# A change to a kernel

A Trainium2 kernel in raw Bass. Each change is traced through the code before it is run; then its result is given, and at the end why.

## The kernel

This version passes the check below. Parts that the changes do not touch are left out, as marked.

~~~python
from contextlib import ExitStack
import concourse.bass as bass
from concourse import mybir
F32 = mybir.dt.float32
I32 = mybir.dt.int32
BF16 = mybir.dt.bfloat16
F16 = mybir.dt.float16
ALU = mybir.AluOpType
ACT = mybir.ActivationFunctionType
X_AXIS = mybir.AxisListType.X
BIG = 1.0e30
TINY = 1.0e-30
# ... lines 13 to 15 left out
class Count:
    def __init__(self, n=0):
        self.n = n
        self.reg = None
        self.per = 0
    def up(self, k=1):
        self.n += k
        return self.at()
    def at(self, ahead=0):
        if self.reg is None:
            return self.n + ahead
        return self.reg * self.per + (self.n + ahead)
    def enter(self, reg, per):
        self.reg, self.per, self.first = reg, per, self.n
    def leave(self, turns):
        assert self.n - self.first == self.per, (self.n - self.first, self.per)
        self.n = self.first + self.per * turns
        self.reg = None
def gnn_kernel(nc, x, src, dst, edge_attr, W_gat, attn_l, attn_r, W_ih, W_hh, b_ih, b_hh,
               lambda_max, cheb_W, cheb_b, src_W, src_b, dst_W, dst_b, attn, weight, beta, out):
    N, D = x.shape
    E = src.shape[0]
    H = attn_l.shape[0]
    P = 128
    NP = 125
    J = N // NP
    T = E // NP
    L = 25
    CH = T // L
    TURNS = (CH - 3) // 2
    HG = D + 1
    C0 = H * HG + H
    C1 = HG + 1
# ... lines 49 to 53 left out
    YROW = CELLS * CELLS * CORNERS * D
# ... lines 55 to 59 left out
    GROUPS = [range(g, min(g + GT, J)) for g in range(0, J, GT)]
    MID = N // 2
    assert MID <= 2048
    BANK = 512
# ... lines 64 to 69 stand in the diff
            return ctx.enter_context(nc.sbuf_tensor(name, shape, dt))
        def sem(name):
            return ctx.enter_context(nc.semaphore(name))
        def dram(name, shape, dt=F32):
            return nc.dram_tensor(name, shape, dt, kind="Internal").ap()
        tab0_dram = dram("tab0_dram", (N, W0))
        tab_cheb_dram = [dram("tab_cheb0_dram", (N, D)), dram("tab_cheb1_dram", (N, D))]
        tab_fsrc_dram = dram("tab_fsrc_dram", (N, D))
# ... lines 78 to 83 stand in the diff
        starts32_dram = dram("starts32_dram", (P * T, D))
        scan0_dram = dram("scan0_dram", (P * T, C0))
# ... lines 86 to 88 left out
        fence = sb("fence", [P, 2])
        same = sb("same", [NP, T])
        ident = sb("ident", [P, P])
        ones = sb("ones", [P, P])
# ... lines 93 to 100 left out
        node_f = sb("node_f", [NP, J])
# ... lines 102 to 111 left out
        rows = sb("rows", [P, 2, L * W0])
        scan = sb("scan", [P, 2, L * C0])
        edges_d = sb("edges_d", [P, T * D])
# ... lines 115 to 125 left out
        small = sb("small", [NP, 4, H])
        X = sb("X", [NP, J, D])
# ... lines 128 to 134 stand in the diff
        work2 = sb("work2", [NP, J, D])
# ... lines 136 to 146 stand in the diff
        w_lr = sb("w_lr", [D, 2 * H])
# ... lines 148 to 152 left out
        w_x = sb("w_x", [D + 1, P])
# ... lines 154 to 159 left out
        ps = ctx.enter_context(nc.psum_tensor("ps", [P, 8, 512], F32))
        consts_made = sem("consts_made")
# ... lines 162 to 164 left out
        weights_loaded = sem("weights_loaded")
        starts_cleared = sem("starts_cleared")
        vec_done = sem("vec_done")
# ... lines 168 to 173 left out
        vec_for_sync = sem("vec_for_sync")
# ... lines 175 to 183 left out
        local_in = sem("local_in")
# ... lines 185 to 190 stand in the diff
        chunk_scanned = sem("chunk_scanned")
        rows_turned = sem("rows_turned")
        scan_stored = [sem("scan_stored0"), sem("scan_stored1")]
        slot_in = [sem(f"slot_in{c}") for c in range(SLOTS)]
        slot_idx_in = [sem(f"slot_idx_in{c}") for c in range(SLOTS)]
# ... lines 196 to 203 left out
        src_grid = src.rearrange("(p t) -> p t", t=T)
# ... lines 205 to 208 left out
        def chunks(eng, counts, step, between=None):
            before = [c.n for c, per in counts]
            step(0, 0, 0)
            step(1, 1, L)
            if between:
                between()
            counts = [(c, c.n - n if per is None else per) for (c, per), n in zip(counts, before)]
            with eng.Fori(0, TURNS) as turn:
                for c, per in counts:
                    c.enter(turn, per)
                step(2, 0, turn * (2 * L) + 2 * L)
                step(3, 1, turn * (2 * L) + 3 * L)
            for c, per in counts:
                c.leave(TURNS)
            step(CH - 1, 0, (CH - 1) * L)
        PASSES = {
            "gat": (tab0_dram, W0, scan0_dram, C0, H),
            "cheb0": (tab_cheb_dram[0], D, scanD_dram, D, 0),
            "cheb1": (tab_cheb_dram[1], D, scanD_dram, D, 0),
            "gatv2": (tab_fsrc_dram, D, scan1_dram, C1, 1),
# ... lines 229 to 234 stand in the diff
            z = [free[:, b * C * L:(b + 1) * C * L].rearrange("p (c t) -> p c t", t=L) for b in range(2)]
# ... lines 236 to 238 left out
        at = 2 * LS * YROW
# ... lines 240 to 253 left out
        with nc.Block() as block:
            @block.sync
            def _(sp):
# ... lines 257 to 263 stand in the diff
                    (att_lr[:, 0, :], attn_l.rearrange("h f -> (h f)").partition_broadcast(D)),
                    (att_lr[:, 1, :], attn_r.rearrange("h f -> (h f)").partition_broadcast(D)),
# ... lines 266 to 289 left out
                for a in range(0, T * D, 2 * L * C0):
                    sp.dma_start(flat[:, a:a + 2 * L * C0], whole).then_inc(starts_cleared, SLOT)
                def store_table(a, t):
                    sp.wait_ge(vec_for_sync, vec_sync.up())
                    sp.dma_start(nodes(a), t).then_inc(table_stored, SLOT)
                def load_edges(a, width, lots):
# ... lines 296 to 301 stand in the diff
                    def step(k, b, t0):
# ... lines 303 to 322 stand in the diff
                store_table(tab_cheb_dram[1], tabf[0:NP, 0:J * D])
                run_pass("cheb1")
# ... lines 325 to 360 left out
            def _(pool):
# ... lines 362 to 364 left out
                fences = Count()
# ... lines 366 to 369 left out
                pool.memset(first_i[:, :], 0).then_inc(consts_made, 1)
                pool.memset(end_i[:, :], 0).then_inc(consts_made, 1)
                pool.memset(start_i[:, :], int(SKIP)).then_inc(consts_made, 1)
                pool.memset(mend_get_i[:, :], 0).then_inc(consts_made, 1)
                pool.memset(mend_put_i[:, :], int(SKIP)).then_inc(consts_made, 1)
# ... lines 375 to 383 stand in the diff
                    (before_pq, ALU.is_gt, 0, 1, -1),
                    (shift, ALU.is_equal, 1, 1, -1),
                ]:
                    pool.affine_select(t[:, :], ones[:, :], [[st, P]], op, 0.0, base=base,
                                       channel_multiplier=cm).then_inc(consts_made, 1)
# ... lines 389 to 397 left out
                def run_pass(name):
                    table, width, scan_dram, C, heads = PASSES[name]
                    n = ORDER.index(name)
                    def step(k, b, t0):
                        pool.wait_ge(idx_in[b], loaded[b].up(SLOT))
                        if k >= 2:
                            pool.wait_ge(rows_used, used.up())
                        if fences.n:
                            pool.wait_ge(fence_done, fences.at())
# ... lines 407 to 413 stand in the diff
                    for b in range(2):
                        pool.wait_ge(scan_stored[b], stored[b].up(SLOT * ((CH + 1 - b) // 2)))
# ... lines 416 to 434 left out
                pool.wait_ge(vec_for_sync, 5)
                scatter_starts(starts32_dram, D)
# ... lines 437 to 442 stand in the diff
                slots_used = Count()
# ... lines 444 to 450 left out
                with pool.Fori(0, CH - 1) as turn:
# ... lines 452 to 464 stand in the diff
                gather(first_row[:, 0:D], tab_xn_dram, first_i[:, 0:1], first_in)
                run_pass("agnn")
            @block.tensor
            def _(pe):
                operand, group, copied = Count(), Count(), Count()
                def in_groups(product, groups=GROUPS):
                    for tiles in groups:
                        n = group.n
                        if n >= 2:
                            pe.wait_ge(group_copied, n - 1)
                        for a, j in enumerate(tiles):
                            ins = product(ps[:, n % 2, :], a, j)
                        ins.then_inc(group_in_psum, 1)
                        group.up()
                def all_copied():
# ... lines 480 to 487 stand in the diff
# ... lines 488 to 490 left out
                    for h in range(heads):
                        ins = pe.matmul(ps[0:NP, 6, h * NP:(h + 1) * NP], ones[0:NP, 0:NP], diag[:, h, :],
# ... lines 493 to 495 left out
                    for h in range(heads):
                        ins = pe.transpose(ps[0:NP, 7, h * NP:(h + 1) * NP], cross[:, h * NP:(h + 1) * NP],
# ... lines 498 to 505 left out
                def sum_into_sources():
                    hot, act_hot, part = Count(), Count(), Count()
                    def turn_of(begin, end):
                        for c in range(SLOTS):
                            pe.wait_ge(parts_ready, part.up())
                            for t in range(LS):
# ... lines 512 to 515 left out
                                for at in range(0, N, BANK):
                                    n = min(BANK, N - at)
                                    ins = pe.matmul(ps[0:3 * D, at // BANK, 0:n], parts[:, c, t, :],
# ... lines 519 to 522 left out
                    with pe.Fori(0, CH - 2) as turn:
                        part.enter(turn, SLOTS)
                        act_hot.enter(turn, len(ACT_HOT))
                        hot.enter(turn, L - len(ACT_HOT))
                        turn_of(False, False)
# ... lines 528 to 538 stand in the diff
                pe.wait_ge(vec_for_pe, operand.up())
# ... lines 540 to 556 left out
                in_groups(lambda bank, a, j: pe.transpose(bank[:, a * NP:(a + 1) * NP], aggn[:, j, :],
                                                          ident[0:NP, 0:NP]))
# ... lines 559 to 565 stand in the diff
                mend("cheb1")
# ... lines 567 to 570 left out
                in_groups(lambda bank, a, j: pe.matmul(bank[0:D, a * NP:(a + 1) * NP], w_cheb[:, :],
# ... lines 572 to 578 stand in the diff
                in_groups(lambda bank, a, j: pe.transpose(bank[0:D, a * NP:(a + 1) * NP], X[:, j, :],
# ... lines 580 to 591 left out
            def _(act):
                group, arg, value = Count(), Count(), Count()
                def copy_groups(place, source, func=ACT.Copy, groups=GROUPS):
                    for tiles in groups:
                        bank = ps[:, group.n % 2, :]
# ... lines 597 to 603 left out
                def columns(tiles):
# ... lines 605 to 610 stand in the diff
                        act.wait_ge(scan_stored[b], stored[b].at())
# ... lines 612 to 615 left out
                def softmax_pass(name):
# ... lines 617 to 623 stand in the diff
                            keep.rearrange("p (h g) t -> p h g t", g=HG)[:, :, :, 1:L],
                            rw[:, b, 0, 0:heads, 1:L].unsqueeze(2).broadcast_to([NP, heads, HG, L - 1]),
                            ACT.Copy).then_inc(keep_ready, 1)
                        to, of, maxima = turn_rows(k, b, C, z[b])
# ... lines 628 to 640 stand in the diff
                        nc.scalar.activation(keep[:, :, 1:L],
                                             samec[:, b, 1:L].unsqueeze(1).broadcast_to([NP, D, L - 1]),
                                             ACT.Copy).then_inc(act_for_vec, 1)
# ... lines 644 to 651 stand in the diff
                apply(ACT.Sqrt, nodew[:, 4, :])
# ... lines 653 to 671 left out
                for j in range(J):
# ... lines 673 to 678 left out
                    for v in range(CELLS):
                        for a in range(2):
                            ins = nc.scalar.activation(
                                to[:, v, :, a, :].rearrange("p u (b c) -> p u b c", b=2),
                                made_[:, a:a + CELLS, v:v + 2, :], ACT.Copy)
                    ins.then_inc(group_copied, 1)
# ... lines 685 to 690 stand in the diff
                            if (c, t) not in ACT_HOT:
                                continue
                            if half.n:
                                act.wait_ge(act_onehot_ready, half.at())
# ... lines 695 to 715 left out
            def _(vec):
# ... lines 717 to 726 left out
                def settle():
                    vec.wait_ge(vec_done, own.up())
# ... lines 729 to 734 left out
                vec.memset(smallT[D:D + 1, :], 1.0)
# ... lines 736 to 742 stand in the diff
                vec.tensor_copy(base_f[:, :], base_i[0:NP, :])
                vec.tensor_copy(ends[:, 1:2], dst_i[:, T - 1:T]).then_inc(vec_done, 1)
                settle()
                for i in range(2):
                    ins = vec.tensor_scalar(diag[:, i, :], ident[0:NP, 0:NP], ends[:, i:i + 1], None, ALU.mult)
# ... lines 748 to 754 stand in the diff
                vec.tensor_copy(w_ihT[:, :], ps[:, 2, 0:3 * D])
                for h in range(H):
                    ins = vec.tensor_copy(w_gatBD[h * D:(h + 1) * D, h * D:(h + 1) * D],
                                          ps[h * D:(h + 1) * D, 2, 3 * D:4 * D])
                ins.then_inc(vec_for_pe, 1)
# ... lines 760 to 789 left out
                settle()
# ... lines 791 to 796 stand in the diff
                vec.tensor_copy(tab[0:NP, :, 0:D], X[:, :, :])
                vec.tensor_copy(scat[0:NP, :, 0:H], lr[:, :, H:2 * H])
                vec.tensor_copy(tab[0:NP, :, D:W0], lr).then_inc(vec_for_sync, 1)
                flat = work[:, :, :].rearrange("p j c -> p (j c)")[:, 0:T]
                vec.tensor_scalar(flat, dst_i[:, :], ends[:, 0:1], None, ALU.is_equal).then_inc(vec_done, 1)
# ... lines 802 to 840 left out
                def fill_edges(width, at, filled=vec_done):
# ... lines 842 to 844 left out
                    vec.tensor_copy(ed[:, 0, :], first_row[0:NP, at:at + width]).then_inc(vec_done, 1)
                    settle()
                    for c in range(width):
                        ins = vec.tensor_tensor_scan(ed[:, :, c], same[:, :], ed[:, :, c], 0.0, ALU.mult, ALU.add)
# ... lines 849 to 854 stand in the diff
# ... lines 855 to 862 left out
                def softmax_pass(name, logits):
                    table, width, scan_dram, C, heads = PASSES[name]
                    z, keep, n = scan_views(name)
# ... lines 866 to 872 stand in the diff
                        for h in range(heads):
                            ins = vec.tensor_tensor_scan(mrun[:, b, h, 1:L + 1], brk[:, :], logit[:, h, :],
                                                         mrun[:, 1 - b, h, L:L + 1], ALU.add, ALU.max)
                        ins.then_inc(vec_done, 1)
                        settle()
                        m_now, m_before = mrun[:, b, 0:heads, 1:L + 1], mrun[:, b, 0:heads, 0:L]
                        vec.tensor_tensor(rw[:, b, 1, 0:heads, :], logit[:, 0:heads, :], m_now, ALU.subtract)
                        vec.tensor_tensor(rw[:, b, 0, 0:heads, :], m_before, m_now, ALU.subtract).then_inc(vec_done, 1)
                        settle()
                        vec.tensor_tensor(rw[:, b, 0, 0:heads, :], rw[:, b, 0, 0:heads, :],
                                          brk[:, :].unsqueeze(1).broadcast_to([NP, heads, L]), ALU.add)\
                            .then_inc(vec_for_act, 1)
                        zh = z[b].rearrange("p (h g) t -> p h g t", g=HG)
                        vec.wait_ge(act_for_vec, act_n.up())
                        w = rw[:, b, 1, 0:heads, :]
                        vec.tensor_tensor(zh[:, :, 0:D, :], w.unsqueeze(2).broadcast_to([NP, heads, D, L]),
                                          r[:, :, 0:D].rearrange("p t f -> p f t").unsqueeze(1)
                                          .broadcast_to([NP, heads, D, L]), ALU.mult).then_inc(rows_used, 1)
                        vec.tensor_copy(zh[:, :, D, :], w).then_inc(vec_done, 1)
                        settle()
                        used.up()
                        if scanned.n:
                            vec.wait_ge(chunk_scanned, scanned.at())
                        for h in range(heads):
                            one_head = slice(h * HG, (h + 1) * HG)
                            ins = vec.scalar_tensor_tensor(z[b][:, one_head, 0], z[1 - b][:, one_head, L - 1],
                                                           rw[:, b, 0, h, 0:1], z[b][:, one_head, 0],
                                                           ALU.mult, ALU.add)
                        ins.then_inc(vec_done, 1)
# ... lines 902 to 909 stand in the diff
                    ins.then_inc(vec_for_pe, 1)
# ... lines 911 to 949 left out
                def sum_pass(name):
                    z, keep, n = scan_views(name)
                    start_scans(name)
# ... lines 953 to 967 stand in the diff
                    a = agg[0:NP, :, 0:heads * HG].rearrange("p j (h g) -> p j h g", g=HG)
# ... lines 969 to 997 left out
# ... lines 998 to 1003 stand in the diff
                    vec.tensor_tensor(logit[:, :, :], r[:, :, D:D + H].rearrange("p t h -> p h t"), ed, ALU.add)\
# ... lines 1005 to 1034 left out
                settle()
# ... lines 1036 to 1041 stand in the diff
                settle()
                vec.scalar_tensor_tensor(aggn[:, :, D:2 * D], work[:, :, :], scal[:, 3:4], work2[:, :, :],
                                         ALU.mult, ALU.add).then_inc(vec_done, 1)
# ... lines 1045 to 1050 stand in the diff
                vec.scalar_tensor_tensor(work2[:, :, :], aggn[:, :, D:2 * D], scal[:, 6:7], X[:, :, :],
                                         ALU.mult, ALU.subtract).then_inc(vec_done, 1)
                settle()
                vec.scalar_tensor_tensor(aggn[:, :, 2 * D:3 * D], work[:, :, :], scal[:, 5:6], work2[:, :, :],
                                         ALU.mult, ALU.add).then_inc(vec_for_pe, 1)
# ... lines 1056 to 1061 stand in the diff
                    vec.tensor_tensor(prod[:, :, :], r, ed, ALU.add).then_inc(vec_done, 1)
# ... lines 1063 to 1111 left out
                def spline_turn(t0, first):
# ... lines 1113 to 1119 left out
                    for c in range(SLOTS):
# ... lines 1121 to 1140 left out
                        for t in range(LS):
# ... lines 1142 to 1146 left out
                            if not first or c:
                                vec.wait_ge(onehot_used, hot_used.at())
                            vec.tensor_scalar(hots[t], nodes16[:, :], srcc[:, c, t:t + 1], None, ALU.is_equal)\
# ... lines 1150 to 1155 stand in the diff
                        [(c, SLOT * LS) for c in slot_n]
# ... lines 1157 to 1178 left out
                vec.tensor_tensor(scat[0:NP, :, :], X[:, :, :], over(per_node(RN), D), ALU.mult)\
                    .then_inc(vec_for_sync, 1)
                vec.wait_ge(vec_for_sync, 7)
                vec.tensor_tensor(work[:, :, :], scat[0:NP, :, :], scat[0:NP, :, :], ALU.mult).then_inc(vec_done, 1)
                settle()
# ... lines 1184 to 1189 stand in the diff
                    vec.tensor_tensor(prod[:, :, :], r[:, :, 0:D], ed, ALU.mult).then_inc(vec_done, 1)
# ... lines 1191 to 1241 left out
    shape = inputs["x"].shape
# ... lines 1243 to 1246 left out
~~~

## The check

Each version is built for the chip and then run in the instruction-level simulator with its race detector on. The run must end, and the outputs must be finite and agree with the reference within bounds. A version can fail by a data race, a semaphore race, a deadlock, NaN or inf, wrong values, a read of memory that it has not written, or a refusal by the build. The simulator fills memory that was never written with NaN and refuses most reads of bytes that still belong to an earlier tile.

## Change 1, to the kernel above

~~~diff
--- before.py
+++ after.py
@@ -64,6 +64,9 @@
     LS = 5
     SLOTS = L // LS
     ACT_HOT = [(c, t) for c in range(SLOTS) for t in range(LS) if t == 4]
+    PG = 4
+    PE_COLS = 2 * PG
+    DMA_COLS = L - PE_COLS
     SLOT = 16
     with ExitStack() as ctx:
         def sb(name, shape, dt=F32):
@@ -78,6 +81,7 @@
         tab_fdst_dram = dram("tab_fdst_dram", (N, D))
         tab_y_dram = dram("tab_y_dram", (N * CELLS * CELLS, CORNERS * D))
         cell_dram = dram("cell_dram", (E,), I32)
+        srcT_dram = dram("srcT_dram", (T, NP), F16)
         tab_x3_dram = dram("tab_x3_dram", (N, HG))
         tab_xn_dram = dram("tab_xn_dram", (N, D))
         starts4_dram = dram("starts4_dram", (P * T, H))
@@ -128,7 +132,7 @@
         agg = sb("agg", [P, J, C0])
         aggn = sb("aggn", [NP, J, P])
         bigT = sb("bigT", [P, J * NP])
-        smallT = sb("smallT", [D + 1, J * NP])
+        smallT = sb("smallT", [P, J * NP])
         tab = sb("tab", [P, J, W0])
         scat = sb("scat", [P, J, D])
         work = sb("work", [NP, J, D])
@@ -136,11 +140,14 @@
         rden = sb("rden", [NP, J, H])
         first_row = sb("first_row", [P, W0])
         attr = sb("attr", [NP, T, 2])
-        src_i = sb("src_i", [NP, T], I32)
         src_f = sb("src_f", [NP, T])
         srcc = sb("srcc", [NP, SLOTS, LS])
         srcc_neg = sb("srcc_neg", [NP, SLOTS, LS])
         nodes16 = sb("nodes16", [NP, N], F16)
+        node_c = sb("node_c", [NP, J])
+        src16 = sb("src16", [P, 2, PE_COLS * NP], F16)
+        three = sb("three", [P, 2, PG * NP], BF16)
+        stacks = sb("stacks", [P, D + HG + D + H], BF16)
         stack3 = sb("stack3", [3 * D, D])
         w_gat = sb("w_gat", [D, P])
         att_lr = sb("att_lr", [D, 2, P])
@@ -185,6 +192,17 @@
         agg_in = sem("agg_in")
         idx_in = [sem("idx_in0"), sem("idx_in1")]
         rows_in = [sem("rows_in0"), sem("rows_in1")]
+        srcT_made = sem("srcT_made")
+        srcT_turned = sem("srcT_turned")
+        srcT_ready = sem("srcT_ready")
+        srcT_stored = sem("srcT_stored")
+        src16_in = [sem("src16_in0"), sem("src16_in1")]
+        source_hots_ready = sem("source_hots_ready")
+        parts_gathered = sem("parts_gathered")
+        parts_copied = sem("parts_copied")
+        rows_gathered = sem("rows_gathered")
+        rows_filled = sem("rows_filled")
+        nodes16_made = sem("nodes16_made")
         fence_done = sem("fence_done")
         rows_used = sem("rows_used")
         keep_ready = sem("keep_ready")
@@ -229,6 +247,25 @@
             "agnn": (tab_x3_dram, HG, scan1_dram, C1, 1),
         }
         ORDER = list(PASSES)
+        GATHERED = {name: HG if name == "agnn" else D + H if name == "gat" else D for name in PASSES}
+        STACKS = {D: stacks[0:3 * D, 0:D], HG: stacks[0:3 * HG, D:D + HG],
+                  D + H: stacks[0:3 * (D + H), D + HG:2 * D + HG + H]}
+        def table_parts(name):
+            w = GATHERED[name]
+            return nodes16[:, :].bitcast(BF16)[:, 0:J * 3 * w].rearrange("p (j c) -> p j c", j=J)
+        def flat2(t):
+            return t[0:NP, :, :].rearrange("p a b -> p (a b)")
+        def source_hots(name):
+            if name == "gat":
+                lots = [flat2(agg), flat2(aggn), bigT[0:NP, :], edges_d[0:NP, T * H + 3 * H * HG * L:],
+                        flat2(work), flat2(work2)]
+            elif name in ("cheb0", "cheb1"):
+                lots = [edges_d[0:NP, :]]
+            else:
+                lots = [flat2(agg), flat2(aggn), smallT[0:NP, :], scan[0:NP, 0, L * C1:], scan[0:NP, 1, L * C1:]]
+            n = PG * NP
+            cut = [a.bitcast(BF16)[:, i * n:(i + 1) * n] for a in lots for i in range(2 * a.shape[1] // n)]
+            return cut[0:J], cut[J:2 * J]
         def scan_views(name):
             C = max(PASSES[name][4], 0) * HG or D
             free = edges_d[0:NP, T * H:] if name == "gat" else bigT[0:NP, :]
@@ -257,7 +294,7 @@
                 vec_sync, scanned = Count(), Count()
                 gathered = [Count(), Count()]
                 sp.dma_start(dst_i[:, :], dst_grid).then_inc(graph_loaded, SLOT)
-                sp.dma_start(src_i[:, :], src_grid).then_inc(weights_loaded, SLOT)
+                sp.dma_start(src_f[:, :].bitcast(I32), src_grid).then_inc(weights_loaded, SLOT)
                 sp.dma_start(X[:, :, :].rearrange("p j c -> p (j c)"), nodes(x)).then_inc(x_loaded, SLOT)
                 for t, a in [
                     (w_gat[:, :], W_gat),
@@ -296,6 +333,7 @@
                     sp.wait_ge(scattered, lots * SLOT)
                     sp.dma_start(edges_d[:, 0:T * width], a.rearrange("(p t) c -> p (t c)", t=T))\
                         .then_inc(edges_in, SLOT)
+                hots_n = Count()
                 def run_pass(name, between=None):
                     table, width, scan_dram, C, heads = PASSES[name]
                     grid = scan_dram.rearrange("(p t) c -> p (t c)", t=T)
@@ -303,20 +341,32 @@
                         if gathered[b].n or k >= 2:
                             sp.wait_ge(rows_in[b], gathered[b].at())
                         sp.dma_start(idx[0:NP, b, :], src_grid[:, bass.ds(t0, L)]).then_inc(idx_in[b], SLOT)
-                        gathered[b].up(SLOT * L)
+                        gathered[b].up(SLOT * DMA_COLS)
+                        if hots_n.n and k == 0:
+                            sp.wait_ge(source_hots_ready, hots_n.at())
+                        if k >= 2:
+                            sp.wait_ge(source_hots_ready, hots_n.at(-2))
+                        hots_n.up(2)
+                        sp.dma_start(src16[0:NP, b, :], srcT_dram[bass.ds(t0 + DMA_COLS, PE_COLS), :]
+                                     .rearrange("t p -> (t p)").partition_broadcast(NP)).then_inc(src16_in[b], SLOT)
                         if k >= 2:
                             store(b, t0 - 2 * L)
                     def store(b, t0):
                         sp.wait_ge(rows_turned, scanned.up())
                         sp.dma_start(grid[:, bass.ds(t0 * C, L * C)], scan[:, b, 0:L * C])\
                             .then_inc(scan_stored[b], SLOT)
-                    chunks(sp, [(gathered[0], SLOT * L), (gathered[1], SLOT * L), (scanned, 2)], step,
+                    chunks(sp, [(gathered[0], None), (gathered[1], None), (scanned, 2), (hots_n, 4)], step,
                            between)
                     store(1, (CH - 2) * L)
                     store(0, (CH - 1) * L)
                 tabf = tab[:, :, :].rearrange("p j c -> p (j c)")
                 scatf = scat[:, :, :].rearrange("p j c -> p (j c)")
+                sp.wait_ge(srcT_ready, 1)
+                TP = T // 5
+                sp.dma_start(srcT_dram.rearrange("(i t) p -> t i p", t=TP),
+                             src16[0:TP, 0, 0:5 * NP].rearrange("t (i p) -> t i p", i=5)).then_inc(srcT_stored, SLOT)
                 store_table(tab0_dram, tabf[0:NP, :])
+                sp.wait_ge(srcT_stored, SLOT)
                 run_pass("gat", lambda: load_edges(starts4_dram, H, J))
                 store_table(tab_cheb_dram[0], tabf[0:NP, 0:J * D])
                 run_pass("cheb0")
@@ -375,9 +425,7 @@
                 pool.memset(idx[:, :, :], 0).then_inc(consts_made, 1)
                 pool.iota(node_i[:, :], [[1, J]], base=0, channel_multiplier=J).then_inc(consts_made, 1)
                 pool.iota(base_i[:, :], [[1, 1]], base=0, channel_multiplier=T).then_inc(consts_made, 1)
-                pool.iota(nodes16[:, :], [[1, N]], base=-MID, channel_multiplier=0,
-                          allow_small_or_imprecise_dtypes=True).then_inc(consts_made, 1)
-                pool.wait_ge(consts_made, 11)
+                pool.wait_ge(consts_made, 10)
                 for t, op, base, cm, st in [
                     (ident, ALU.is_equal, 0, 1, -1),
                     (before_qp, ALU.is_gt, 0, -1, 1),
@@ -407,7 +455,7 @@
                         pool.tensor_tensor(fence[:, b:b + 1], ones[:, 0:1], ones[:, 1:2], ALU.add)\
                             .then_inc(fence_done, 1)
                         fences.up()
-                        for t in range(L):
+                        for t in range(DMA_COLS):
                             gather(rows[:, b, t * width:(t + 1) * width], table, idx[:, b, t:t + 1], rows_in[b])
                     chunks(pool, [(loaded[0], SLOT), (loaded[1], SLOT), (used, 2), (fences, 2)], step)
                     used.up(2)
@@ -437,6 +485,8 @@
                 pool.wait_ge(table_stored, tables.up(2 * SLOT))
                 gather(first_row[:, 0:D], tab_fdst_dram, first_i[:, 0:1], first_in)
                 run_pass("gatv2")
+                pool.iota(nodes16[:, :], [[1, N]], base=-MID, channel_multiplier=0,
+                          allow_small_or_imprecise_dtypes=True).then_inc(nodes16_made, 1)
                 for b in range(2):
                     pool.wait_ge(products_stored[b], SLOT * ((J // LS + 1 - b) // 2))
                 idx_n = [Count() for c in range(SLOTS)]
@@ -452,13 +502,19 @@
                     for c in idx_n:
                         c.enter(turn, SLOT)
                     slots_used.enter(turn, SLOTS)
+                    fences.enter(turn, SLOTS)
                     for c in range(SLOTS):
                         pool.wait_ge(slot_idx_in[c], idx_n[c].up(SLOT))
                         pool.wait_ge(slot_used, slots_used.up())
+                        pool.wait_ge(fence_done, fences.at())
+                        pool.tensor_tensor(fence[:, 0:1], ones[:, 0:1], ones[:, 1:2], ALU.add)\
+                            .then_inc(fence_done, 1)
+                        fences.up()
                         gather_slot(c)
                 for c in idx_n:
                     c.leave(CH - 1)
                 slots_used.leave(CH - 1)
+                fences.leave(CH - 1)
                 pool.wait_ge(vec_for_sync, 7)
                 scatter_starts(starts32_dram, D)
                 pool.wait_ge(table_stored, tables.up(2 * SLOT))
@@ -480,8 +536,36 @@
                     pe.wait_ge(group_copied, group.n)
                 def tile_T(t, j):
                     return t[:, j * NP:(j + 1) * NP]
+                hots_n, filled = Count(), Count()
+                def gather_rows(name):
+                    w = GATHERED[name]
+                    hots_, table_ = source_hots(name), table_parts(name)
+                    n = PG * NP
+                    def step(k, b, t0):
+                        for g in range(2):
+                            if hots_n.n >= 2 or k >= 1:
+                                pe.wait_ge(parts_copied, hots_n.at(-1))
+                            pe.wait_ge(source_hots_ready, hots_n.up())
+                            for j in range(J):
+                                ins = pe.matmul(ps[0:3 * w, 2 + g, 0:n], table_[:, j, :], hots_[g][j],
+                                                start=(j == 0), stop=(j == J - 1))
+                            ins.then_inc(parts_gathered, 1)
+                        if filled.n and k == 0:
+                            pe.wait_ge(rows_filled, filled.at())
+                        if k >= 2:
+                            pe.wait_ge(rows_filled, filled.at(-1))
+                        filled.up()
+                        for g in range(2):
+                            pe.wait_ge(parts_copied, hots_n.at(g - 1))
+                            for i in range(PG):
+                                at = (g * PG + i) * w
+                                ins = pe.matmul(ps[0:NP, 4 + b, at:at + w], three[0:3 * w, g, i * NP:(i + 1) * NP],
+                                                STACKS[w], start=True, stop=True)
+                        ins.then_inc(rows_gathered, 1)
+                    chunks(pe, [(hots_n, 4), (filled, 2)], step)
                 def mend(name):
                     table, width, scan_dram, C, heads = PASSES[name]
+                    gather_rows(name)
                     if heads == 0:
                         pe.wait_ge(rows_turned, (ORDER.index(name) + 1) * CH)
                         pe.matmul(ps[0:NP, 6, 0:C], carry_qp[:, :], scan[0:NP, 0, (L - 1) * C:L * C],
@@ -528,11 +612,17 @@
                     for n in (part, act_hot, hot):
                         n.leave(CH - 2)
                     turn_of(False, True)
-                pe.wait_ge(consts_made, 15)
+                pe.wait_ge(consts_made, 14)
                 pe.wait_ge(weights_loaded, SLOT * (18 + KU))
                 pe.transpose(ps[:, 2, 0:3 * D], w_ih[:, :], ident[0:3 * D, 0:3 * D])
                 pe.transpose(ps[:, 2, 3 * D:4 * D], w_gat[:, :], ident[0:D, 0:D])
                 pe.transpose(ps[0:D, 3, 0:3 * D], w_hh[:, :], ident[0:3 * D, 0:3 * D]).then_inc(pe_for_vec, 1)
+                pe.wait_ge(srcT_made, 1)
+                TP = T // 5
+                for i in range(5):
+                    ins = pe.transpose(ps[0:TP, 6 + i // 4, i % 4 * NP:(i % 4 + 1) * NP],
+                                       src_f[:, i * TP:(i + 1) * TP], ident[0:NP, 0:NP])
+                ins.then_inc(srcT_turned, 1)
                 pe.wait_ge(x_loaded, SLOT)
                 in_groups(lambda bank, a, j: pe.transpose(bank[0:D, a * NP:(a + 1) * NP], X[:, j, :],
                                                           ident[0:NP, 0:NP]))
@@ -559,7 +649,7 @@
                 all_copied()
                 def gates(bank, a, j):
                     pe.matmul(bank[0:NP, a * P:(a + 1) * P], tile_T(bigT, j), w_agg[:, :], start=True, stop=False)
-                    return pe.matmul(bank[0:NP, a * P:(a + 1) * P], tile_T(smallT, j), w_x[:, :],
+                    return pe.matmul(bank[0:NP, a * P:(a + 1) * P], tile_T(smallT, j)[0:D + 1, :], w_x[:, :],
                                      start=False, stop=True)
                 in_groups(gates)
                 mend("cheb0")
@@ -572,7 +662,7 @@
                                                        bigT[0:3 * D + 1, j * NP:(j + 1) * NP],
                                                        start=True, stop=True))
                 all_copied()
-                in_groups(lambda bank, a, j: pe.matmul(bank[0:NP, a * 2 * D:(a + 1) * 2 * D], tile_T(smallT, j),
+                in_groups(lambda bank, a, j: pe.matmul(bank[0:NP, a * 2 * D:(a + 1) * 2 * D], tile_T(smallT, j)[0:D + 1, :],
                                                        w_sd[:, :], start=True, stop=True))
                 mend("gatv2")
                 pe.wait_ge(vec_for_pe, operand.up())
@@ -605,6 +695,32 @@
                     return slice(tiles[0] * NP, (tiles[-1] + 1) * NP)
                 scanned, stored = Count(), [Count(), Count()]
                 gathered = [Count(), Count()]
+                filled, used = Count(), Count()
+                def copy_gathered(k, b, name):
+                    width, w = PASSES[name][1], GATHERED[name]
+                    for g in range(2):
+                        if filled.n or k >= 1:
+                            act.wait_ge(rows_gathered, filled.at())
+                        parts_n.up()
+                        act.wait_ge(parts_gathered, parts_n.at())
+                        nc.scalar.activation(three[0:3 * w, g, :], ps[0:3 * w, 2 + g, 0:PG * NP], ACT.Copy)\
+                            .then_inc(parts_copied, 1)
+                    if filled.n and k == 0:
+                        act.wait_ge(rows_used, filled.at())
+                    if k >= 2:
+                        act.wait_ge(rows_used, filled.at(-1))
+                    act.wait_ge(rows_gathered, filled.up())
+                    nc.scalar.activation(
+                        rows[0:NP, b, DMA_COLS * width:L * width].rearrange("p (t c) -> p t c", c=width)[:, :, 0:w],
+                        ps[0:NP, 4 + b, 0:PE_COLS * w].rearrange("p (t c) -> p t c", c=w), ACT.Copy)\
+                        .then_inc(rows_filled, 1)
+                parts_n = Count()
+                def ahead(name, step):
+                    def both(k, b, t0):
+                        step(k, b, t0)
+                        if k < CH - 1:
+                            copy_gathered(k + 1, 1 - b, name)
+                    return both
                 def turn_rows(k, b, C, z):
                     act.wait_ge(chunk_scanned, scanned.up())
                     if stored[b].n or k >= 2:
@@ -617,7 +733,7 @@
                     table, width, scan_dram, C, heads = PASSES[name]
                     z, keep, n = scan_views(name)
                     def step(k, b, t0):
-                        gathered[b].up(SLOT * L)
+                        gathered[b].up(SLOT * DMA_COLS)
                         apply(ACT.Exp, rw[:, b, :, 0:heads, :])
                         act.wait_ge(act_for_vec, value.at())
                         nc.scalar.activation(
@@ -628,13 +744,16 @@
                         nc.scalar.activation(maxima, mrun[:, b, 0:heads, 1:L + 1].rearrange("p h t -> p t h"),
                                              ACT.Copy)
                         nc.scalar.activation(to, of, ACT.Copy).then_inc(rows_turned, 1)
+                    copy_gathered(0, 0, name)
                     chunks(act, [(arg, 2), (value, 2), (scanned, 2), (stored[0], SLOT), (stored[1], SLOT),
-                                 (gathered[0], SLOT * L), (gathered[1], SLOT * L)], step)
+                                 (gathered[0], SLOT * DMA_COLS), (gathered[1], SLOT * DMA_COLS),
+                                 (filled, 2), (parts_n, 4)], ahead(name, step))
                     apply(ACT.Exp, cross[:, 0:heads * NP + heads])
                 def sum_pass(name):
                     z, keep, n = scan_views(name)
                     def step(k, b, t0):
-                        act.wait_ge(rows_in[b], gathered[b].up(SLOT * L))
+                        act.wait_ge(rows_in[b], gathered[b].up(SLOT * DMA_COLS))
+                        act.wait_ge(rows_filled, filled.at())
                         nc.scalar.activation(z[b], rows[0:NP, b, 0:L * D].rearrange("p (t c) -> p c t", c=D),
                                              ACT.Copy).then_inc(rows_used, 1)
                         act.wait_ge(vec_for_act, arg.up())
@@ -644,8 +763,10 @@
                         value.up()
                         to, of, _ = turn_rows(k, b, D, z[b])
                         nc.scalar.activation(to, of, ACT.Copy).then_inc(rows_turned, 1)
+                    copy_gathered(0, 0, name)
                     chunks(act, [(arg, 2), (value, 2), (scanned, 2), (stored[0], SLOT), (stored[1], SLOT),
-                                 (gathered[0], SLOT * L), (gathered[1], SLOT * L)], step)
+                                 (gathered[0], SLOT * DMA_COLS), (gathered[1], SLOT * DMA_COLS),
+                                 (filled, 2), (parts_n, 4)], ahead(name, step))
                 def layer_norm():
                     apply(ACT.Sqrt, nodew[:, 7, :])
                 copy_groups(lambda tiles: smallT[0:D, columns(tiles)], lambda bank, n: bank[0:D, 0:n * NP])
@@ -685,6 +806,8 @@
                 sources, half, hot_used = Count(), Count(), Count(-L)
                 def one_hots(first):
                     act.wait_ge(sources_ready, sources.up())
+                    if first:
+                        act.wait_ge(nodes16_made, 1)
                     for c in range(SLOTS):
                         for t in range(LS):
                             hot_used.up()
@@ -736,7 +859,7 @@
                 vec.memset(same[:, 0:1], 0.0).then_inc(vec_done, 1)
                 settle()
                 vec.wait_ge(graph_loaded, SLOT)
-                vec.wait_ge(consts_made, 15)
+                vec.wait_ge(consts_made, 14)
                 vec.tensor_copy(ends[:, 0:1], dst_i[:, 0:1])
                 vec.tensor_copy(first_i[0:NP, :], dst_i[:, 0:1])
                 vec.tensor_copy(node_f[:, :], node_i[0:NP, :])
@@ -748,7 +871,14 @@
                 ins.then_inc(vec_for_pe, 1)
                 vec.tensor_tensor(same[:, 1:T], dst_i[:, 1:T], dst_i[:, 0:T - 1], ALU.is_equal)
                 vec.wait_ge(weights_loaded, SLOT * (18 + KU))
-                vec.tensor_scalar(src_f[:, :], src_i[:, :], -float(MID), None, ALU.add)
+                vec.tensor_scalar(src_f[:, :], src_f[:, :].bitcast(I32), -float(MID), None, ALU.add)\
+                    .then_inc(srcT_made, 1)
+                vec.tensor_scalar(node_c[:, :], node_f[:, :], -float(MID), None, ALU.add)
+                for w in STACKS:
+                    vec.tensor_tensor(STACKS[w], ident[0:3 * w, 0:w], ident[0:3 * w, w:2 * w], ALU.add)\
+                        .then_inc(vec_done, 1)
+                    settle()
+                    vec.tensor_tensor(STACKS[w], STACKS[w], ident[0:3 * w, 2 * w:3 * w], ALU.add)
                 for i in range(3):
                     vec.tensor_copy(stack3[i * D:(i + 1) * D, :], ident[i * D:(i + 1) * D, i * D:(i + 1) * D])
                 vec.wait_ge(pe_for_vec, pe_n.up())
@@ -791,6 +921,10 @@
                 vec.tensor_copy(row_of[0:NP, :], per_node(ROW)).then_inc(vec_for_pool, 1)
                 vec.wait_ge(pe_for_vec, pe_n.up())
                 vec.tensor_copy(w_agg[:, 0:3 * D], ps[:, 5, 0:3 * D])
+                TP = T // 5
+                vec.wait_ge(srcT_turned, 1)
+                vec.tensor_copy(src16[0:TP, 0, 0:4 * NP], ps[0:TP, 6, 0:4 * NP])
+                vec.tensor_copy(src16[0:TP, 0, 4 * NP:5 * NP], ps[0:TP, 7, 0:NP]).then_inc(srcT_ready, 1)
                 vec.wait_ge(x_loaded, SLOT)
                 vec.wait_ge(pe_for_vec, pe_n.up())
                 lr = ps[0:NP, 3, 0:J * 2 * H].rearrange("p (j c) -> p j c", j=J)
@@ -849,6 +983,41 @@
                     ins.then_inc(filled, 1)
                     if filled is vec_done:
                         settle()
+                hots_n, filled = Count(), Count()
+                src16_n = [Count(), Count()]
+                def make_source_hots(k, b, name):
+                    hots_ = source_hots(name)
+                    vec.wait_ge(src16_in[b], src16_n[b].up(SLOT))
+                    for g in range(2):
+                        if hots_n.n >= 2 or k >= 1:
+                            vec.wait_ge(parts_gathered, hots_n.at(-1))
+                        for j in range(J):
+                            ins = vec.tensor_scalar(hots_[g][j], src16[0:NP, b, g * PG * NP:(g + 1) * PG * NP],
+                                                    node_c[:, j:j + 1], None, ALU.is_equal)
+                        ins.then_inc(source_hots_ready, 1)
+                        hots_n.up()
+                def begin_pass(name, table_, stores):
+                    w = GATHERED[name]
+                    rest = scan[0:NP, 1, 0:J * w].rearrange("p (j c) -> p j c", j=J)
+                    high, mid, low = (table_parts(name)[:, :, i * w:(i + 1) * w] for i in range(3))
+                    vec.wait_ge(vec_for_sync, stores)
+                    vec.tensor_copy(high, table_).then_inc(vec_done, 1)
+                    settle()
+                    vec.tensor_tensor(rest, table_, high, ALU.subtract).then_inc(vec_done, 1)
+                    settle()
+                    vec.tensor_copy(mid, rest).then_inc(vec_done, 1)
+                    settle()
+                    vec.tensor_tensor(rest, rest, mid, ALU.subtract).then_inc(vec_done, 1)
+                    settle()
+                    vec.tensor_copy(low, rest)
+                    make_source_hots(0, 0, name)
+                def ahead(name, step):
+                    def both(k, b, t0):
+                        if k < CH - 1:
+                            make_source_hots(k + 1, 1 - b, name)
+                        step(k, b, t0)
+                    return both
+                HOT_COUNTS = [(hots_n, 4), (filled, 2), (src16_n[0], SLOT), (src16_n[1], SLOT)]
                 def start_scans(name):
                     z, keep, n = scan_views(name)
                     vec.memset(z[1][:, :, L - 1:L], 0.0)
@@ -866,7 +1035,8 @@
                     start_scans(name)
                     def step(k, b, t0):
                         r = rows[0:NP, b, 0:L * width].rearrange("p (t w) -> p t w", w=width)
-                        vec.wait_ge(rows_in[b], gathered[b].up(SLOT * L))
+                        vec.wait_ge(rows_in[b], gathered[b].up(SLOT * DMA_COLS))
+                        vec.wait_ge(rows_filled, filled.up())
                         vec.tensor_scalar(brk[:, :], same[:, bass.ds(t0, L)], -1.0, BIG, ALU.add, ALU.mult)
                         logits(r, t0)
                         vec.tensor_copy(mrun[:, b, 0:heads, 0:1], mrun[:, 1 - b, 0:heads, L:L + 1])
@@ -902,8 +1072,8 @@
                         settle()
                         vec.wait_ge(keep_ready, kept.up())
                         scan_chunk(z, keep, b)
-                    chunks(vec, [(gathered[0], SLOT * L), (gathered[1], SLOT * L), (own, None), (act_n, 2),
-                                 (kept, 2), (used, 2), (scanned, 2)], step)
+                    chunks(vec, [(gathered[0], SLOT * DMA_COLS), (gathered[1], SLOT * DMA_COLS), (own, None), (act_n, 2),
+                                 (kept, 2), (used, 2), (scanned, 2)] + HOT_COUNTS, ahead(name, step))
                     for h in range(heads):
                         ins = vec.tensor_scalar(diag[:, h, :], ident[0:NP, 0:NP], mrun[:, 0, h, L:L + 1], None,
                                                 ALU.mult)
@@ -953,15 +1123,16 @@
                     def step(k, b, t0):
                         vec.tensor_scalar(samec[:, b, :], same[:, bass.ds(t0, L)], 1.0, None, ALU.mult)\
                             .then_inc(vec_for_act, 1)
-                        gathered[b].up(SLOT * L)
+                        gathered[b].up(SLOT * DMA_COLS)
+                        filled.up()
                         vec.wait_ge(act_for_vec, act_n.up())
                         vec.wait_ge(chunk_scanned, scanned.at())
                         vec.scalar_tensor_tensor(z[b][:, :, 0], z[1 - b][:, :, L - 1], samec[:, b, 0:1],
                                                  z[b][:, :, 0], ALU.mult, ALU.add).then_inc(vec_done, 1)
                         settle()
                         scan_chunk(z, keep, b)
-                    chunks(vec, [(gathered[0], SLOT * L), (gathered[1], SLOT * L), (own, None), (act_n, 2),
-                                 (scanned, 2)], step)
+                    chunks(vec, [(gathered[0], SLOT * DMA_COLS), (gathered[1], SLOT * DMA_COLS), (own, None), (act_n, 2),
+                                 (scanned, 2)] + HOT_COUNTS, ahead(name, step))
                     used.up(CH)
                     finish_sums()
                 def divide(heads):
@@ -998,6 +1169,8 @@
                 used, kept = Count(), Count()
                 tabD = tab[:, :, :].rearrange("p j c -> p (j c)")[0:NP, 0:J * D].rearrange("p (j c) -> p j c", c=D)
                 tabG = tab[:, :, :].rearrange("p j c -> p (j c)")[0:NP, 0:J * HG].rearrange("p (j c) -> p j c", c=HG)
+                vec.wait_ge(starts_cleared, SLOT * (1 + T * D // (2 * L * C0)))
+                begin_pass("gat", tab[0:NP, :, 0:D + H], 1)
                 fill_edges(H, D + H)
                 def gat_logits(r, t0):
                     ed = edges_d[0:NP, bass.ds(t0 * H, L * H)].rearrange("p (t h) -> p h t", h=H)
@@ -1036,6 +1209,7 @@
                 layer_norm()
                 vec.tensor_copy(aggn[:, :, 0:D], X[:, :, :])
                 vec.tensor_tensor(tabD, X[:, :, :], over(per_node(DINV), D), ALU.mult).then_inc(vec_for_sync, 1)
+                begin_pass("cheb0", tabD, 2)
                 sum_pass("cheb0")
                 vec.tensor_tensor(work[:, :, :], agg[0:NP, :, 0:D], over(per_node(DSOME), D), ALU.mult)
                 vec.tensor_scalar(work2[:, :, :], X[:, :, :], scal[:, 4:5], None, ALU.mult).then_inc(vec_done, 1)
@@ -1045,6 +1219,7 @@
                 settle()
                 vec.tensor_tensor(tabD, aggn[:, :, D:2 * D], over(per_node(DINV), D), ALU.mult)\
                     .then_inc(vec_for_sync, 1)
+                begin_pass("cheb1", tabD, 3)
                 sum_pass("cheb1")
                 vec.memset(bigT[3 * D:3 * D + 1, :], 1.0)
                 vec.tensor_tensor(work[:, :, :], agg[0:NP, :, 0:D], over(per_node(DSOME), D), ALU.mult)
@@ -1056,6 +1231,7 @@
                 vec.wait_ge(group_copied, group_n.up(3 * len(GROUPS)))
                 vec.tensor_copy(tabD, aggn[:, :, 0:D]).then_inc(vec_for_sync, 1)
                 vec.tensor_copy(scat[0:NP, :, :], aggn[:, :, D:2 * D]).then_inc(vec_for_sync, 1)
+                begin_pass("gatv2", tabD, 5)
                 fill_edges(D, 0)
                 def gatv2_logits(r, t0):
                     ed = edges_d[0:NP, bass.ds(t0 * D, L * D)].rearrange("p (t c) -> p t c", c=D)
@@ -1150,6 +1326,7 @@
                                 .then_inc(onehot_ready, 1)
                 slots_n, made, act_made = Count(), Count(), Count()
                 before = own.n
+                vec.wait_ge(nodes16_made, 1)
                 spline_turn(0, True)
                 with vec.Fori(0, CH - 1) as turn:
                     per_turn = [(slots_n, SLOTS), (made, L - len(ACT_HOT)), (act_made, len(ACT_HOT)), (hot_used, L), (own, own.n - before)] + \
@@ -1184,6 +1361,7 @@
                 vec.tensor_reduce(per_node(TMP), work[:, :, :], X_AXIS, ALU.add).then_inc(vec_done, 1)
                 settle()
                 vec.tensor_scalar(per_node(SELF), per_node(TMP), scal[:, 1:2], None, ALU.mult)
+                begin_pass("agnn", tabG, 7)
                 fill_edges(D, 0)
                 def agnn_logits(r, t0):
                     ed = edges_d[0:NP, bass.ds(t0 * D, L * D)].rearrange("p (t c) -> p t c", c=D)
~~~

### Trace

1. The hunks, in order.
 - New constants: PG=4, PE_COLS=8, DMA_COLS=17.
 - DRAM `srcT_dram` (T, NP) F16.
 - `smallT` grows to P partitions. `src_i` goes. `node_c`, `src16`, `three` and `stacks` arrive.
 - Eleven semaphore names are added.
 - Helpers `GATHERED`, `STACKS`, `table_parts` (over `nodes16`) and `source_hots` (over agg, aggn, bigT, edges_d, work, work2, smallT, scan).
 - SP: `src_f` load, 17-column counts, `src16` broadcasts, `srcT_dram` store.
 - Pool: `nodes16` iota moved behind gatv2, 17 gathers, fences in the slot loop.
 - PE: `gather_rows` on banks 2 to 5, source transposes on banks 6 and 7, `smallT` slices.
 - ACT: `copy_gathered`.
 - DVE: stacks, `make_source_hots`, `begin_pass`, waits on `rows_filled`.

2. Sizes. The clear loop steps 2*L*C0. With D=32 and H=4 (3D, HG=33, C0=136, W0=40 fit the slices), the step is 6800, and equal-shaped DMAs want T=425, CH=17, TP=85. N is not printed; J=25 is consistent with the buffers and is used below.

3. Do the hot buffers suffice? Each is 500 bf16, and 2J=50 are needed.
 - gat: agg 6800/500=13, aggn 12, bigT 12, edges_d tail 13600-1700-9900=2000 floats gives 8, work 3, work2 3, total 51.
 - cheb: edges_d gives 54.
 - The rest: 13+12+12+10+10=57.
 - `table_parts`: J*3*36=2700 of 3125 columns.
 All fit.

4. Do hots collide with live data?
 - gat: z and keep take the 9900 floats after T*H in edges_d, and hots start behind them; `load_edges` writes only 0:T*H.
 - cheb: z is in bigT and hots are in edges_d.
 - gatv2 and agnn: hots start at column L*C1=850 of scan. Turned rows and the store use 0:850, and `rest` uses at most 25*33=825.
 agg is refilled only after Pool's `scan_stored` waits, which follow the last `rows_turned` and so the last PE gather.

5. `smallT` hots overwrite row D, the ones row. The printed readers of that row are `gates` and `w_sd`, both sliced to `[0:D+1, :]` and both before gatv2's hots. `begin_pass("gatv2")` follows `vec.wait_ge(group_copied, ...)`, so PE has read it. Lines 580 to 591 are left out. A reader there still taking an unsliced `tile_T(smallT, j)` would have 128 rows instead of 33; no such reader is printed.

6. `src_f`: the DMA writes I32 bits, and DVE subtracts MID in place after `weights_loaded`. PE waits `srcT_made`; its five [125,85] transposes fill bank 6 (500 columns) and bank 7 (125). DVE increments `srcT_made` before it waits `pe_for_vec`, and PE increments `pe_for_vec` before it waits `srcT_made`, so there is no cycle. DVE copies after `srcT_turned`, SP stores after `srcT_ready`, and `sp.wait_ge(srcT_stored, SLOT)` closes both the DRAM read and the reuse of src16 slot 0. Values are at most 2048 in size, exact in F16.

7. Meaning. src16 column t*NP+p holds src[p,t]. Hot row q is compared with `node_c` = q*J+j-MID, which matches the node layout. The first matmul gives [3w,500]: 108 rows, 500 columns, one bank. The second sums high, mid and low through the stack into [125,w], at most 8*36=288 columns of a bank. Each of its matmuls has `start=True` with a single contribution, so the PSUM page's rule that a first matmul clears a bank's bits but not its data does no harm. Its eight outputs occupy disjoint columns.

8. src16 reuse on SP. At k=2, n=base+4, so `hots_n.at(-2)` asks base+2, which is chunk 0. In the loop, step 2 asks 4*turn+base+2 and step 3 two more. At k=0 of a later pass it asks all 34 of the previous pass. No DMA overwrites a live slot.

9. Hot reuse on DVE. Chunk 1, g=0: n=2, asks `parts_gathered`>=1; g=1 asks 2. Chunk 16, g=1: n=33, asks 32. Each names the same g of the preceding chunk. PE asks `parts_copied` with the same arithmetic before rewriting bank 2+g.

10. `three` and banks 4 and 5. ACT chunk k waits `rows_gathered`>=base+k before overwriting `three`. PE's second stage asks 2k+1 and 2k+2 copies. Bank 4+b at k=2 asks `rows_filled`>=base+1. The other engine's read is complete before each rewrite, so no bank collision appears.

11. rows. ACT writes columns 17 to 24 after `rows_used`: base+1 at k=2, all of the previous pass at k=0. DVE waits `rows_filled`>=k+1. In the sum pass ACT's own counter stands at k+1 when step k runs. gat fills 36 of 40 columns, and the printed readers take 0:D and D:D+H.

12. Can the lookahead deadlock? At step k DVE first builds hots k+1, needing PE's parts of chunk k. Those need copies of chunk k-1, made by ACT after its step k-2. They also need hots k, built at DVE step k-1. SP's broadcast k+1 needs `rows_turned` through chunk k-2, already reached. For k=0, hots 0 come from `begin_pass`, and ACT makes copy 0 before its first Exp. Nothing waits forward.

13. Loop counts. DVE builds hots 0 outside, 1 and 2 before the loop, two per turn for 7 turns: 17. The last step skips the lookahead. Per turn: hots 4, filled 2, each src16 counter 16, ACT parts 4; the `leave` assertions hold. `gathered` with `None` measures one 272 increment. Fences gain exactly SLOTS per slot turn.

14. `begin_pass("gat")` reuses scan, apparently the clear source. It waits 16*(1+13600/6800)=48 on `starts_cleared`, the count of the two printed clears and one other. Each split operation settles; `low` precedes the hots on the FIFO Vector queue, and the hot increment publishes it to PE.

15. `nodes16` has two lives. Pool's iota follows gatv2's final stores, which depend on the last PE table read. ACT and DVE each wait `nodes16_made`. agnn's table write follows `vec_for_sync` 7, reached after the spline sum. PE needed every one-hot for that sum, though its copy-out lines are not printed. Removing one constant turns 11 to 10 and 15 to 14.

16. Legality. Pool touches no PSUM. ACT and DVE write bf16 and F16 into SBUF only. Matmul operands are bf16 pairs, and the transposes are fp32. New space is about 4000+2000+202+100-1700 bytes per partition; the total cannot be formed.

17. Weighing. No printed fault remains. The riskiest access is the reuse of `nodes16` as both table and spline index; Pool's `scan_stored` waits and `nodes16_made` close it. What is left is unseen aliasing of the borrowed buffers and space. The forecast is a pass.

Verdict before the run: it passes the check (chance of passing: 77 in 100).

### Result

The version passed the check.

## Why change 1 passed

A near version failed with a data race:

~~~text
RaceCondition: Single-core race (core 0)
WRITE(scan) without proper synchronization with prior op READ(scan) that updates starts_cleared to 48, but this WRITE only waited on starts_cleared >= 0. The prior op is SDMA packets on HWDGE queue of SP (qSPDynamicHW) engines 0,1,2,3,4,5,6,7,8,9,10,11,12,13,14,15 (#26 on engine 0).
Prior Instruction I-79 :  SP DMACopy out=[dt.float32@starts32_dram_set+6800:[[13600, 128], [1, 6800]]] in=[dt.float32@scan_set:[[6800, 128], [1, 6800]]] queue=qSPDynamicHW mode=Copy oob_is_err=True cce_op=AluOpType.bypass single_packet=False ant_dge_precooked=True  update:S[starts_cleared]+=16
[cut]
~~~

From that version to this one (the hunks that bear on the fault; 6 others are left out):

~~~diff
--- before.py
+++ after.py
@@ -1163,5 +1170,6 @@
                 tabD = tab[:, :, :].rearrange("p j c -> p (j c)")[0:NP, 0:J * D].rearrange("p (j c) -> p j c", c=D)
                 tabG = tab[:, :, :].rearrange("p j c -> p (j c)")[0:NP, 0:J * HG].rearrange("p (j c) -> p j c", c=HG)
-                begin_pass("gat", tab[0:NP, :, 0:D + H])
+                vec.wait_ge(starts_cleared, SLOT * (1 + T * D // (2 * L * C0)))
+                begin_pass("gat", tab[0:NP, :, 0:D + H], 1)
                 fill_edges(H, D + H)
                 def gat_logits(r, t0):
~~~

The place most likely to break is the first scratch write to `scan`. `begin_pass("gat", ...)` borrows `scan[0:NP, 1, 0:J * w]` as `rest`, long before the passes turn rows into it, while SP's clearing DMAs may still read `scan` as their zero source. The line that keeps it right is `vec.wait_ge(starts_cleared, SLOT * (1 + T * D // (2 * L * C0)))`.

The message's strides give T*D = 13600 and 2*L*C0 = 6800, so the wait is 16*(1+2) = 48, exactly the value that I-79 brings the semaphore to. I-79 reads 6800 floats of each partition of `scan`. The near version called `begin_pass` without that wait, and the message says the write waited only for 0. The writing instruction is not named; likely it is the subtraction into `rest`.

The rule comes from the message and the DMA page: a DMA's source is known to be free once its full semaphore count has arrived. In the kernel before the change no `begin_pass` wrote `scan`; the wait that guarded its first rewrite there is not printed.

The added `vec.wait_ge(vec_for_sync, stores)` and the slot-loop fences guard other accesses; what each prevents alone is not run.

On a chip. No chip run of this version is shown, and a pass in the simulator leaves that open.

The trace in hindsight. The forecast was right. Step 14 decided it: it found the borrowing of `scan` and recounted the wait as 48, which the message confirms, together with the strides 13600 and 6800. Step 14's "apparently the clear source" is settled by I-79's input, `scan_set`. Steps 5 and 15 leaned on left-out lines (a further `smallT` reader, the spline's copy-out), and step 16 left the space total open; the pass settles these for the simulator and the build. Apart from the value 7 for agnn in step 15, the trace did not test the wait on `vec_for_sync` inside `begin_pass`.

To carry over. When a change borrows an existing buffer as early scratch, list every DMA still reading it as a source, not only its writers, and check that the borrower is ordered after the full semaphore count of every one of them.
